# A change to a kernel

A Trainium2 kernel in raw Bass. Each change is traced through the code before it is run; then its result is given, and at the end why.

## The inputs

The reference program's inputs, by name, type and shape:

~~~text
L0_attn_x: float32 [1, 2048, 128]
L0_attn_norm_in_w: float32 [128]
L0_attn_conv_w: float32 [128, 1, 4]
L0_attn_conv_b: float32 [128]
L0_attn_Wq: float32 [128, 512]
L0_attn_Wk: float32 [128, 512]
L0_attn_Wv: float32 [128, 512]
L0_attn_Wo: float32 [512, 128]
L0_attn_Wspike: float32 [128, 512]
L0_attn_Wau: float32 [128, 64]
L0_attn_bau: float32 [64]
L0_attn_Wad: float32 [64, 512]
L0_attn_bad: float32 [512]
L0_attn_alpha_spike: float32 [1, 8, 64]
L0_attn_Wbeta: float32 [128, 8]
L0_attn_bbeta: float32 [8]
L0_attn_beta_spike: float32 [1, 8, 64]
L0_attn_head_norm_w: float32 [8, 64]
L0_attn_Wu1: float32 [128, 64]
L0_attn_bu1: float32 [64]
L0_attn_Wu2: float32 [64, 128]
L0_attn_bu2: float32 [128]
L0_attn_ff_norm_w: float32 [128]
L0_attn_Wff1: float32 [128, 512]
L0_attn_Wff3: float32 [128, 512]
L0_attn_Wff2: float32 [512, 128]
L0_ffn_w1: float32 [128, 512]
L0_ffn_b1: float32 [512]
L0_ffn_w2: float32 [512, 128]
L0_ffn_b2: float32 [128]
L0_c: float32 [1, 128]
L0_wmod: float32 [128, 768]
L1_attn_wq: float32 [128, 128]
L1_attn_wk: float32 [128, 128]
L1_attn_wv: float32 [128, 128]
L1_attn_wo: float32 [128, 128]
L1_ffn_ln_gamma: float32 [128]
L1_ffn_ln_beta: float32 [128]
L1_ffn_fc1_q: int32 [128, 512]
L1_ffn_fc1_scales: float32 [1, 512]
L1_ffn_fc1_bias: float32 [512]
L1_ffn_fc2_q: int32 [512, 128]
L1_ffn_fc2_scales: float32 [4, 128]
L1_ffn_fc2_bias: float32 [128]
L1_c: float32 [1, 128]
L1_wmod: float32 [128, 768]
~~~

## The kernel

This version passes the check below. Parts that the changes do not touch are left out, as marked.

~~~python
from contextlib import ExitStack
import concourse.bass as bass
from concourse import mybir
F32 = mybir.dt.float32
I32 = mybir.dt.int32
U8 = mybir.dt.uint8
ALU = mybir.AluOpType
ACT = mybir.ActivationFunctionType
AX = mybir.AxisListType.X
P = 128
T, D = 2048, 128
NT = T // P
H, HD = 8, 64
# ... lines 14 to 23 left out
UPPER = [8, 16, 32, 64]
LEVELS = [1, 2, 4] + UPPER
# ... lines 26 to 28 left out
class Steps:
# ... lines 30 to 34 left out
    def at(self, name, i=0):
        return i * len(self.names) + self.index[name] + self.credit
    def before(self, name, i):
        return self.at(name, i) - len(self.names)
# ... lines 39 to 44 left out
def setup_phase(nc, m, a):
    with ExitStack() as ctx:
# ... lines 47 to 53 left out
        pool_done = ctx.enter_context(nc.semaphore("setup_pool_done"))
# ... lines 55 to 58 left out
        vec = steps("""
            eps c0 sum mean center var_sum norm c1 c2 c3
            ones_c g_neg g_max g_sign g_sign2 g_fin rows_c1 cols_c1
            h1 h hvar rms_in conv_w tap0 tap1 tap2 tap3 floor s1 s2 silu
            spike_beta masks first_neg flags states""" + " drive1 drive3 drive5 drive7 drive9 drive11 drive13 drive15")
# ... lines 64 to 83 left out
        def _(eng):
# ... lines 85 to 90 left out
            eng.affine_select(out=m.ident[:, :], in_=m.ident[:, :], compare_op=ALU.not_equal, fill=1.0,
                                   base=0, pattern=[[-1, P]], channel_multiplier=1).then_inc(pool_done, pool.one("ident"))
# ... lines 93 to 98 left out
            for k, (v, step, s) in enumerate(tables):
                nb = v.shape[1]
                eng.affine_select(out=v, in_=v, compare_op=ALU.is_ge, fill=0.0, base=0,
                                       pattern=[[-step, nb], [0, s]], channel_multiplier=1).then_inc(pool_done, pool.one(f"from{k}"))
                eng.wait_ge(pool_done, pool.at(f"from{k}"))
                eng.affine_select(out=v, in_=v, compare_op=ALU.is_ge, fill=0.0, base=s - 1,
                                       pattern=[[step, nb], [0, s]], channel_multiplier=-1).then_inc(pool_done, pool.one(f"upto{k}"))
                eng.wait_ge(pool_done, pool.at(f"upto{k}"))
            eng.affine_select(out=own, in_=own, compare_op=ALU.is_ge, fill=0.0, base=0,
# ... lines 108 to 275 left out
def spike_phase(nc, m):
    SURE = 3
    with ExitStack() as ctx:
# ... lines 279 to 288 left out
        def _(eng):
# ... lines 290 to 320 left out
            with eng.Fori(0, SURE) as _:
                a_pass()
            with eng.If(changed() > 0):
                with eng.Fori(0, NT - SURE) as _:
                    with eng.If(changed() > 0):
                        a_pass()
def delta_phase(nc, m):
    with ExitStack() as ctx:
        delta_tensors(nc, ctx, m)
        HALVES = "ab"
        names = {
            "tensor_back": " ".join(f"base{n}" for n in range(4))
            + "".join(f" up{s}{x}" for s in UPPER for x in HALVES) + " tra trb"
            + "".join(f" X{s}a X{s}b" + f" XTa{s} XTb{s}" for s in LEVELS[1:])
            + " seen kend solved out update",
            "scalar_back": "bt32a bt32b bt64a bt64b tra trb" + "".join(f" X{s}a X{s}b" for s in LEVELS[1:]) + " XT64a XT64b kend solved out",
            "vector_back": " ".join(f"base{n}" for n in range(4)) + " tt"
            + "".join(f" up{s}{x}" for s in UPPER for x in HALVES)
# ... lines 339 to 341 left out
            "scalar_front": "hh k q au_e zb_e zb_ln beta_e n_ln n_rt n_ln2 n_rec lift_p lift_n lift_up lift_all last v",
            "vector_front": "spikes au0 au1 au2 au z zfloor guard b1 b0 active log_a G mid"
            + "".join(f" lo{s} hi{s}" for s in UPPER) + " toend unit b3 beta_k kq_base"
            + "".join(f" kq{s}" for s in UPPER) + " kq_all k_end",
            "pool_front": "square push km_base" + "".join(f" km{s}" for s in UPPER),
        }
        pe, act, vec = (Steps(names[e + "_back"].split(), 1) for e in ("tensor", "scalar", "vector"))
        fpe, fact, fvec, fpool = (Steps(names[e + "_front"].split(), 1) for e in ("tensor", "scalar", "vector", "pool"))
# ... lines 350 to 355 left out
        vector_back = ctx.enter_context(nc.semaphore("vector_back"))
# ... lines 357 to 360 left out
        up_lift = {s: EX[:, n] for n, s in enumerate(UPPER)}
# ... lines 362 to 366 left out
        bt = {s: m.drive[:, :, :].rearrange("p c t -> p (c t)")[:, 1024 * n:1024 * n + 1024].rearrange("p (h t) -> p h t", t=P)
# ... lines 368 to 384 left out
        def _(eng):
            eng.sem_inc(pool_front, fpool.credit)
            def front(n):
                eng.wait_ge(scalar_front, fact.at("q", n))
                eng.wait_ge(tensor_front, fpe.before("qsum", n))
# ... lines 390 to 393 left out
                eng.wait_ge(scalar_front, fact.at("lift_n", n))
                eng.wait_ge(tensor_back, pe.before("base3", n))
                eng.tensor_tensor(m.km[:, :], m.beta_k[:, :], base_n, ALU.mult).then_inc(pool_front, fpool.one("km_base"))
                eng.wait_ge(scalar_front, fact.at("lift_up", n))
                for s in UPPER:
# ... lines 399 to 404 left out
            with eng.Fori(0, NT - 1) as i:
                front(i + 1)
        @block.scalar
        def _(eng):
            nc.scalar.preload_act_table_set("natural_log_exp_and_others")
            eng.sem_inc(scalar_front, fact.credit)
            eng.sem_inc(scalar_back, act.credit)
            def front_tokens(n):
                eng.wait_ge(tensor_front, fpe.before("v", n))
                eng.activation(m.hh_tile[:, :], m.hh[:, tok(n)], ACT.Copy).then_inc(scalar_front, fact.one("hh"))
            def front_kq(n):
                eng.wait_ge(tensor_front, fpe.at("k", n))
                eng.wait_ge(vector_front, fvec.before("kq_all", n))
                eng.wait_ge(pool_front, fpool.before("square", n))
                eng.activation(kq[:, 0, :], m.ps[:, 4, :], ACT.Copy).then_inc(scalar_front, fact.one("k"))
                eng.wait_ge(tensor_front, fpe.at("q", n))
                eng.activation(kq[:, 1, :], m.ps[:, 5, :], ACT.Copy).then_inc(scalar_front, fact.one("q"))
            def front_au(n):
                eng.wait_ge(vector_front, fvec.at("au0", n))
                eng.activation(m.au_e[:, :], m.au_x[:, :], ACT.Exp, scale=-1.0).then_inc(scalar_front, fact.one("au_e"))
            def front_gates(n):
                eng.wait_ge(vector_front, fvec.at("b0", n))
                eng.activation(zbf, zbf, ACT.Exp, scale=-1.0).then_inc(scalar_front, fact.one("zb_e"))
                eng.wait_ge(scalar_front, fact.at("zb_e", n))
                eng.activation(zbf, zbf, ACT.Ln, bias=1.0).then_inc(scalar_front, fact.one("zb_ln"))
            def front_beta(n):
                eng.wait_ge(scalar_front, fact.at("zb_ln", n))
                eng.wait_ge(vector_front, fvec.before("beta_k", n))
                eng.activation(m.beta[:, :], zb[:, 1, :], ACT.Exp, scale=-1.0).then_inc(scalar_front, fact.one("beta_e"))
            def front_norm1(n):
                eng.wait_ge(vector_front, fvec.at("guard", n))
                eng.activation(m.norm[:, :], m.norm[:, :], ACT.Ln).then_inc(scalar_front, fact.one("n_ln"))
            def front_norm2(n):
                eng.wait_ge(scalar_front, fact.at("n_ln", n))
                eng.activation(m.norm[:, :], m.norm[:, :], ACT.Exp, scale=0.5).then_inc(scalar_front, fact.one("n_rt"))
            def front_norm3(n):
                eng.wait_ge(scalar_front, fact.at("n_rt", n))
                eng.activation(m.norm[:, :], m.norm[:, :], ACT.Ln, bias=m.eps[:, 1:2]).then_inc(scalar_front, fact.one("n_ln2"))
                eng.wait_ge(scalar_front, fact.at("n_ln2", n))
                eng.activation(m.norm[:, :], m.norm[:, :], ACT.Exp, scale=-1.0).then_inc(scalar_front, fact.one("n_rec"))
            def front_lift2(n):
                eng.wait_ge(vector_front, fvec.at("mid", n))
                eng.activation(base_p, mid, ACT.Exp).then_inc(scalar_front, fact.one("lift_p"))
                eng.wait_ge(pool_front, fpool.before("km_base", n))
                eng.activation(base_n, mid, ACT.Exp, scale=-1.0).then_inc(scalar_front, fact.one("lift_n"))
            def front_lift(n):
                eng.wait_ge(vector_front, fvec.at("toend", n))
                eng.activation(EX[:, 0:5, :], EX[:, 0:5, :], ACT.Exp).then_inc(scalar_front, fact.one("lift_up"))
            def front_lift3(n):
                eng.activation(all_lift, gf, ACT.Exp).then_inc(scalar_front, fact.one("lift_all"))
            def front_late(n):
                eng.wait_ge(vector_back, vec.before("keep", n))
                eng.activation(m.last[:, :].unsqueeze(2), g3[:, :, P - 1:P], ACT.Exp).then_inc(scalar_front, fact.one("last"))
                eng.wait_ge(tensor_front, fpe.at("v", n))
                eng.wait_ge(vector_back, vec.before("rest", n))
                eng.activation(m.v[:, :], m.ps[:, 3, :], ACT.Copy).then_inc(scalar_front, fact.one("v"))
            def far_blocks(i):
                for n, x in enumerate(HALVES):
# ... lines 463 to 465 left out
                    eng.activation(bt[32][0:32, hs, 32:64], ps[0:32, :, 0, 0:32], ACT.Copy)
                    eng.activation(bt[32][64:96, hs, 96:128], ps[64:96, :, 0, 32:64], ACT.Copy).then_inc(scalar_back, act.one(f"bt32{x}"))
                for n, x in enumerate(HALVES):
# ... lines 469 to 471 left out
                    eng.activation(bt[64][0:HD, hs, HD:P], ps[0:HD, :, 0, :], ACT.Copy).then_inc(scalar_back, act.one(f"bt64{x}"))
            def transposed(i):
                for n, x in enumerate(HALVES):
                    eng.wait_ge(tensor_back, pe.at(f"tr{x}", i))
                    eng.activation(m.tm[:, 4 * n:4 * n + 4, :], m.ps[:, 4 + n, :].rearrange("p (h t) -> p h t", t=P), ACT.Copy).then_inc(scalar_back, act.one(f"tr{x}"))
            def join(i, s):
                for n, x in enumerate(HALVES):
# ... lines 479 to 481 left out
                    dst = head_halves(m.xf, s, hs, 0)
# ... lines 483 to 485 left out
            def last_join(i):
                join(i, 64)
                for n, x in enumerate(HALVES):
                    hs = slice(4 * n, 4 * n + 4)
                    eng.wait_ge(tensor_back, pe.at(f"XT{x}64", i))
                    eng.wait_ge(vector_back, vec.at(f"XT{x}32", i))
                    src = m.ps[0:HD, 6 + n, 256:512].rearrange("p (h c) -> p h c", h=4)
                    eng.activation(m.tt[0:HD, hs, HD:P], src, ACT.Copy, scale=-1.0).then_inc(scalar_back, act.one(f"XT64{x}"))
            def end_rows(i):
                eng.wait_ge(tensor_back, pe.at("kend", i))
                eng.activation(m.k_end_rows[:, :], m.ps[:, 4, :], ACT.Copy).then_inc(scalar_back, act.one("kend"))
            def solved_rows(i):
                eng.wait_ge(tensor_back, pe.at("solved", i))
                eng.activation(m.u_rows[:, :], m.ps[:, 5, :], ACT.Copy).then_inc(scalar_back, act.one("solved"))
# ... lines 500 to 506 left out
            front_au(0)
# ... lines 508 to 516 left out
            with eng.Fori(0, NT - 1) as i:
                front_tokens(i + 1)
                front_kq(i + 1)
                front_au(i + 1)
                far_blocks(i)
                transposed(i)
                join(i, 2)
                join(i, 4)
                join(i, 8)
                front_gates(i + 1)
                join(i, 16)
                front_beta(i + 1)
                front_norm1(i + 1)
                join(i, 32)
                front_norm2(i + 1)
                last_join(i)
                front_norm3(i + 1)
                end_rows(i)
                front_lift2(i + 1)
                solved_rows(i)
                front_lift(i + 1)
                front_lift3(i + 1)
                output(i)
                front_late(i + 1)
            far_blocks(NT - 1)
            transposed(NT - 1)
            for s in LEVELS[1:-1]:
                join(NT - 1, s)
            last_join(NT - 1)
            end_rows(NT - 1)
            solved_rows(NT - 1)
            output(NT - 1)
        @block.tensor
        def _(eng):
            eng.sem_inc(tensor_front, fpe.credit)
            eng.sem_inc(tensor_back, pe.credit)
            def head(h):
                return slice(HD * (h % 2), HD * (h % 2) + HD), slice(P * (h // 2), P * (h // 2) + P)
            def project(bank, w, rhs, rows=P):
# ... lines 556 to 564 stand in the diff
                eng.wait_ge(vector_back, vec.before("up64b", n))
                project(0, m.wad, m.au[:, :]).then_inc(tensor_front, fpe.one("drive_a"))
                eng.wait_ge(pool_front, fpool.at("square", n))
                eng.matmul(m.ps[:, 2, :], m.bd[:, :], square[:, 0:512], start=True, stop=True).then_inc(tensor_front, fpe.one("ksum"))
                eng.matmul(m.ps[:, 3, :], m.bd[:, :], square[:, 512:1024], start=True, stop=True).then_inc(tensor_front, fpe.one("qsum"))
                for c in range(NP):
                    o = m.ps[:, 1, c * P:c * P + P]
                    eng.matmul(o, m.beta_w[:, :, :].rearrange("p h k -> p (h k)")[:, c * P:c * P + P], m.hh[:, tok(n)], start=True, stop=False)
                    ins = eng.matmul(o, m.beta_s[:, c, :], m.spk[:, c, :], start=False, stop=True)
                ins.then_inc(tensor_front, fpe.one("beta"))
            def front_count(n):
                eng.wait_ge(vector_front, fvec.at("z", n))
                eng.matmul(m.ps[:, 0, :], m.bd[:, :], m.spk[:, :, :].rearrange("p c t -> p (c t)"), start=True, stop=True).then_inc(tensor_front, fpe.one("count"))
            def front_late(n):
                eng.wait_ge(vector_back, vec.before("rest", n))
# ... lines 580 to 586 stand in the diff
                eng.wait_ge(vector_back, vec.before("update", i))
                for n in range(4):
                    for j, h in enumerate(base_heads(n)):
# ... lines 590 to 595 stand in the diff
                    at = BANK_OF[s]
                    if s == 8:
                        eng.wait_ge(scalar_back, act.before("out", i))
                        if ahead:
                            eng.wait_ge(scalar_front, fact.at("q", i + 1))
                    if s == 16 and ahead:
                        eng.wait_ge(vector_front, fvec.at("au0", i + 1))
                    for n, x in enumerate(HALVES):
                        if s == 32:
                            eng.wait_ge(vector_back, vec.at(f"base{n}", i))
                        if s == 64:
                            eng.wait_ge(vector_back, vec.at(f"base{2 + n}", i))
                        for h in range(n, H, 2):
                            ks, cs = head(h)
                            half = slice(HD * (h // 2), HD * (h // 2) + HD)
                            ins = eng.matmul(m.ps[:, at + n, P * (h // 2):P * (h // 2) + P], up_lift[s][ks, cs], m.kq_up[s][ks, :, half], start=True, stop=True)
                        ins.then_inc(tensor_back, pe.one(f"up{s}{x}"))
                eng.wait_ge(vector_back, vec.at("tt", i))
                for n, x in enumerate(HALVES):
                    eng.wait_ge(vector_back, vec.at(f"up8{x}", i))
                    for h in range(4 * n, 4 * n + 4):
                        ins = eng.transpose(m.ps[:, 4 + n, P * (h % 4):P * (h % 4) + P], m.tt[:, h, :], m.ident[:, :])
                    ins.then_inc(tensor_back, pe.one(f"tr{x}"))
            def join(i, s):
                def cols(t, which):
                    return t.rearrange("p (b two s) -> p b two s", two=2, s=s)[:, :, which, :]
                for n, x in enumerate(HALVES):
                    if s == 2:
                        eng.wait_ge(scalar_back, act.at(f"tr{x}", i))
                    else:
                        eng.wait_ge(vector_back, vec.at(f"TX{x}{s // 2}", i))
                    for h in range(4 * n, 4 * n + 4):
                        ins = eng.matmul(m.ps[:, 4 + n, HD * (h % 4):HD * (h % 4) + HD], bt[s][:, h, :], cols(m.tm[:, h, :], 0), start=True, stop=True)
                    ins.then_inc(tensor_back, pe.one(f"X{s}{x}"))
                for n, x in enumerate(HALVES):
                    eng.wait_ge(scalar_back, act.at(f"X{s}{x}", i))
                    if s > 2:
                        eng.wait_ge(vector_back, vec.at(f"XT{x}{s // 2}", i))
                    else:
                        eng.wait_ge(vector_back, vec.at(f"up16{x}", i))
                    for h in range(4 * n, 4 * n + 4):
                        eng.matmul(m.ps[:, 6 + n, HD * (h % 4):HD * (h % 4) + HD], m.tt[:, h, :], cols(m.xf[:, h, :], 0), start=True, stop=True)
                    for h in range(4 * n, 4 * n + 4):
                        ins = eng.matmul(m.ps[:, 6 + n, 256 + HD * (h % 4):256 + HD * (h % 4) + HD], m.xf[:, h, :], cols(m.tt[:, h, :], 1), start=True, stop=True)
                    ins.then_inc(tensor_back, pe.one(f"XT{x}{s}"))
            def last_join(i):
# ... lines 642 to 654 stand in the diff
                for h in range(H):
                    ks, cs = head(h)
                    ins = eng.matmul(m.ps[:, 2 + h % 2, HD * (h // 2):HD * (h // 2) + HD], m.kq_all[ks, 0, cs], m.state[ks, h // 2, :], start=True, stop=True)
                ins.then_inc(tensor_back, pe.one("seen"))
                for c in range(NP):
                    ins = eng.transpose(m.ps[:, 4, c * P:c * P + P], m.k_end[:, c * P:c * P + P], m.ident[:, :])
                ins.then_inc(tensor_back, pe.one("kend"))
            def solve(i):
                eng.wait_ge(vector_back, vec.at("rest", i))
                eng.wait_ge(scalar_back, act.at("XT64b", i))
# ... lines 665 to 676 stand in the diff
                ins.then_inc(tensor_back, pe.one("out"))
                for h in range(H):
                    e = HD * (h % 2)
                    ins = eng.matmul(m.ps[e:e + HD, 0, HD * (h // 2):HD * (h // 2) + HD], m.k_end_rows[:, HD * h:HD * h + HD],
                                     m.u_rows[:, HD * h:HD * h + HD], start=True, stop=True)
                ins.then_inc(tensor_back, pe.one("update"))
# ... lines 683 to 695 stand in the diff
                join(i, 4)
                front_count(i + 1)
                join(i, 8)
                join(i, 16)
                join(i, 32)
                eng.wait_ge(vector_front, fvec.at("active", i + 1))
                last_join(i)
# ... lines 703 to 715 stand in the diff
            eng.sem_inc(vector_front, fvec.credit)
            eng.sem_inc(vector_back, vec.credit)
            eng.memset(m.state[:, :, :], 0.0)
            eng.memset(m.xf[:, :, :], 0.0)
            eng.memset(m.a_qk[:, :, :], 0.0)
            eng.memset(m.au[R:R + 1, :], 1.0).then_inc(m.chain_v, 1)
            eng.wait_ge(m.chain_v, 1)
            def front_spikes(n):
                u = m.mem[:, 1:P + 1, :].rearrange("p t (c n) -> p c n t", c=NP)[:, :, bass.ds(n, 1), :]
                eng.wait_ge(tensor_front, fpe.before("count", n))
                eng.wait_ge(pool_front, fpool.before("push", n))
                eng.tensor_scalar(m.spk[:, :, :].unsqueeze(2), u, 1.0, None, ALU.is_gt).then_inc(vector_front, fvec.one("spikes"))
                eng.wait_ge(tensor_front, fpe.at("au", n))
                eng.tensor_scalar(m.au_x[:, :], m.ps[0:R, 6, 0:P], m.bau[:, 0:1], FLOOR, ALU.add, ALU.max).then_inc(vector_front, fvec.one("au0"))
            def front_au(n):
                eng.wait_ge(scalar_front, fact.at("au_e", n))
                eng.tensor_scalar(m.au_e[:, :], m.au_e[:, :], 1.0, None, ALU.add).then_inc(vector_front, fvec.one("au1"))
                eng.wait_ge(vector_front, fvec.at("au1", n))
                eng.reciprocal(m.au_r[:, :], m.au_e[:, :]).then_inc(vector_front, fvec.one("au2"))
                eng.wait_ge(vector_front, fvec.at("au2", n))
                eng.tensor_tensor(m.au[0:R, :], m.au_x[:, :], m.au_r[:, :], ALU.mult).then_inc(vector_front, fvec.one("au"))
            def front_sums(n):
                eng.wait_ge(tensor_front, fpe.at("qsum", n))
                eng.tensor_scalar(m.norm[:, :], m.ps[:, 2:4, :].rearrange("p b c -> p (b c)"), 1e-19, None, ALU.max).then_inc(vector_front, fvec.one("guard"))
                eng.wait_ge(tensor_front, fpe.at("beta", n))
                eng.tensor_tensor(zb[:, 1, :].rearrange("p (c t) -> p c t", t=P), m.ps[:, 1, :].rearrange("p (c t) -> p c t", t=P),
                                  bc(m.beta_bias[:, :].unsqueeze(2), [P, NP, P]), ALU.add).then_inc(vector_front, fvec.one("b1"))
                eng.wait_ge(vector_front, fvec.at("b1", n))
                eng.tensor_scalar(zb[:, 1, :], zb[:, 1, :], BETA_FLOOR, None, ALU.max).then_inc(vector_front, fvec.one("b0"))
            def front_active(n):
                eng.wait_ge(tensor_front, fpe.at("count", n))
                eng.tensor_scalar(m.active[:, :], m.ps[:, 0, :], 0.5, None, ALU.is_gt).then_inc(vector_front, fvec.one("active"))
            def front_z(n):
                eng.wait_ge(tensor_front, fpe.at("drive_a", n))
                eng.wait_ge(pool_front, fpool.at("push", n))
                eng.tensor_tensor(zb[:, 0, :], m.ps[:, 0, :], m.push[:, :, :].rearrange("p c t -> p (c t)"), ALU.add).then_inc(vector_front, fvec.one("z"))
                eng.wait_ge(vector_front, fvec.at("z", n))
                eng.tensor_scalar(zb[:, 0, :], zb[:, 0, :], MIN_LOG_GATE, None, ALU.max).then_inc(vector_front, fvec.one("zfloor"))
            def front_exponents(n):
                eng.wait_ge(scalar_front, fact.at("zb_ln", n))
                eng.wait_ge(vector_front, fvec.at("active", n))
                eng.scalar_tensor_tensor(zb[:, 0, :], zb[:, 0, :], -1.0, m.active[:, :], ALU.mult, ALU.mult).then_inc(vector_front, fvec.one("log_a"))
                eng.wait_ge(scalar_front, fact.before("lift_all", n))
                eng.wait_ge(vector_front, fvec.at("log_a", n))
                eng.tensor_tensor_scan(gf, m.scan_keep[:, :, :].rearrange("p c t -> p (c t)"), zb[:, 0, :], 0.0, ALU.mult, ALU.add).then_inc(vector_front, fvec.one("G"))
                eng.wait_ge(vector_front, fvec.at("G", n))
                gb = gf.rearrange("p (b s) -> p b s", s=BASE)
                eng.tensor_tensor(mid.rearrange("p (b s) -> p b s", s=BASE), gb, bc(gb[:, :, BASE // 2 - 1:BASE // 2], [P, 512 // BASE, BASE]), ALU.subtract).then_inc(vector_front, fvec.one("mid"))
            def front_exponents2(n):
                eng.wait_ge(tensor_back, pe.before("up64b", n))
                for s in UPPER:
                    gs, xs = halves(gf, s), halves(up_lift[s], s)
                    split = bc(gs[:, :, 0, s - 1:s], [P, 256 // s, s])
                    eng.tensor_tensor(xs[:, :, 0, :], split, gs[:, :, 0, :], ALU.subtract).then_inc(vector_front, fvec.one(f"lo{s}"))
                    eng.tensor_tensor(xs[:, :, 1, :], gs[:, :, 1, :], split, ALU.subtract).then_inc(vector_front, fvec.one(f"hi{s}"))
                eng.tensor_tensor(end_lift.rearrange("p (c t) -> p c t", t=P), bc(g3[:, :, P - 1:P], [P, NP, P]), g3, ALU.subtract).then_inc(vector_front, fvec.one("toend"))
            def front_unit(n):
                eng.wait_ge(scalar_front, fact.at("n_rec", n))
                eng.tensor_tensor(kqf, kqf, m.norm[:, :], ALU.mult).then_inc(vector_front, fvec.one("unit"))
                eng.wait_ge(scalar_front, fact.at("beta_e", n))
                eng.tensor_tensor(m.beta[:, :], m.beta[:, :], m.active[:, :], ALU.mult).then_inc(vector_front, fvec.one("b3"))
                eng.wait_ge(vector_front, fvec.at("b3", n))
                eng.wait_ge(pool_front, fpool.before("km64", n))
                eng.tensor_tensor(m.beta_k[:, :], kq[:, 0, :], m.beta[:, :], ALU.mult).then_inc(vector_front, fvec.one("beta_k"))
# ... lines 780 to 788 stand in the diff
                    ins.then_inc(vector_front, fvec.one(f"kq{s}"))
            def front_late(n):
                eng.wait_ge(scalar_front, fact.at("lift_all", n))
                eng.wait_ge(tensor_back, pe.before("out", n))
                eng.wait_ge(vector_front, fvec.at("beta_k", n))
                eng.tensor_tensor(m.kq_all[:, :, :], kq[:, :, :], bc(all_lift.unsqueeze(1), [P, 2, 512]), ALU.mult).then_inc(vector_front, fvec.one("kq_all"))
                eng.tensor_tensor(m.k_end[:, :], m.beta_k[:, :], end_lift, ALU.mult).then_inc(vector_front, fvec.one("k_end"))
            def blocks(i):
                for n in range(4):
                    eng.wait_ge(tensor_back, pe.at(f"base{n}", i))
                    eng.memset(m.wait_word[:, n:n + 1], 0.0)
                    ps = m.ps[:, n, :].rearrange("p (h a t) -> p h a t", h=2, a=2)
                    hs = slice(4 * (n // 2) + n % 2, 4 * (n // 2) + 4, 2)
                    for s in LEVELS[:3]:
                        eng.copy_predicated(head_halves(bt[s], s, hs, 1), mask_of(s, 2),
                                            ps[:, :, 0, :].rearrange("p h (b two s) -> p h b two s", two=2, s=s)[:, :, :, 1, :])
                    eng.copy_predicated(m.a_qk[:, hs, :], bc(m.mask[:, 0:P].unsqueeze(1), [P, 2, P]), ps[:, :, 1, :]).then_inc(vector_back, vec.one(f"base{n}"))
                eng.wait_ge(vector_back, vec.at("base3", i))
                eng.scalar_tensor_tensor(m.tt[:, :, :], bt[1][:, :, :], -1.0, bc(m.ident[:, :].unsqueeze(1), [P, H, P]), ALU.mult, ALU.add).then_inc(vector_back, vec.one("tt"))
                for s in UPPER:
                    at = BANK_OF[s]
                    for n, x in enumerate(HALVES):
                        eng.wait_ge(tensor_back, pe.at(f"up{s}{x}", i))
                        ps = m.ps[:, at + n, :].rearrange("p (h a b s) -> p h a b s", h=4, a=2, s=s)
                        hs = slice(n, H, 2)
                        if s == 8:
                            eng.wait_ge(vector_back, vec.at("base3", i))
                        else:
                            eng.wait_ge(vector_back, vec.at(f"up{s // 2}{x}", i))
                        if s >= 32:
                            eng.wait_ge(scalar_back, act.at(f"bt{s}{x}", i))
                        if s == 64:
                            q = slice(0, HD)
                            ins = eng.tensor_copy(m.a_qk[q, hs, HD:P], ps[q, :, 1, 0, :])
                        elif s == 32:
                            eng.memset(m.wait_word[:, n:n + 1], 0.0)
                            ins = eng.copy_predicated(head_halves(m.a_qk, s, hs, 1), mask_of(s, 4), ps[:, :, 1, :, :])
                        else:
                            eng.tensor_tensor(head_halves(bt[s], s, hs, 1), ps[:, :, 0, :, :], mask_of(s, 4, m.maskf), ALU.mult)
                            ins = eng.copy_predicated(head_halves(m.a_qk, s, hs, 1), mask_of(s, 4), ps[:, :, 1, :, :])
                        ins.then_inc(vector_back, vec.one(f"up{s}{x}"))
            def join(i, s):
                for n, x in enumerate(HALVES):
                    hs = slice(4 * n, 4 * n + 4)
                    eng.wait_ge(tensor_back, pe.at(f"XT{x}{s}", i))
                    v = halves(m.tm[:, hs, :].rearrange("p h t -> p (h t)"), s)[:, :, 0, :]
                    if s > 2:
                        eng.wait_ge(vector_back, vec.at(f"TX{x}{s // 2}", i))
                    eng.tensor_tensor(v, v, m.ps[:, 6 + n, 0:256].rearrange("p (b s) -> p b s", s=s), ALU.subtract).then_inc(vector_back, vec.one(f"TX{x}{s}"))
                    v = halves(m.tt[:, hs, :].rearrange("p h t -> p (h t)"), s)[:, :, 1, :]
                    if s > 2:
                        eng.wait_ge(vector_back, vec.at(f"XT{x}{s // 2}", i))
                    else:
                        eng.wait_ge(vector_back, vec.at("tt", i))
                    eng.scalar_tensor_tensor(v, m.ps[:, 6 + n, 256:512].rearrange("p (b s) -> p b s", s=s), m.first_neg[:, LEVELS.index(s):LEVELS.index(s) + 1], v, ALU.mult, ALU.add).then_inc(vector_back, vec.one(f"XT{x}{s}"))
            def rest(i):
                eng.wait_ge(tensor_back, pe.at("seen", i))
                eng.wait_ge(scalar_front, fact.at("v", i))
                for e in range(2):
                    parity = [t.rearrange("p (c e v) -> p c e v", c=NP, e=2)[:, :, e, :] for t in (m.rest, m.v[:, :])]
                    ins = eng.tensor_tensor(parity[0], parity[1], m.ps[:, 2 + e, 0:256].rearrange("p (c v) -> p c v", c=NP), ALU.subtract)
                ins.then_inc(vector_back, vec.one("rest"))
            def state(i):
                eng.wait_ge(tensor_back, pe.at("out", i))
                eng.tensor_tensor(m.state[:, :, :], m.state[:, :, :], bc(m.last[:, :].unsqueeze(2), [P, NP, HD]), ALU.mult).then_inc(vector_back, vec.one("keep"))
                eng.wait_ge(tensor_back, pe.at("update", i))
                eng.wait_ge(vector_back, vec.at("keep", i))
                eng.tensor_tensor(m.state[:, :, :], m.state[:, :, :], m.ps[:, 0, 0:256].rearrange("p (c v) -> p c v", c=NP), ALU.add).then_inc(vector_back, vec.one("update"))
            eng.wait_ge(beta_bias, 1)
            eng.tensor_copy(m.beta_bias[:, :], m.ps[:, 7, 0:NP]).then_inc(beta_bias, 1)
            eng.wait_ge(beta_bias, 2)
            front_spikes(0)
            front_au(0)
            front_z(0)
            front_sums(0)
            front_active(0)
# ... lines 865 to 871 stand in the diff
                front_spikes(i + 1)
                blocks(i)
                front_au(i + 1)
                join(i, 2)
                front_z(i + 1)
                join(i, 4)
                front_sums(i + 1)
                join(i, 8)
                front_active(i + 1)
                join(i, 16)
                front_exponents(i + 1)
                join(i, 32)
# ... lines 884 to 891 stand in the diff
                join(NT - 1, s)
            rest(NT - 1)
            state(NT - 1)
def allocate(nc, ctx, m):
    def sb(name, shape, dt=F32):
        return ctx.enter_context(nc.sbuf_tensor(name, shape, dt))
    m.ps = ctx.enter_context(nc.psum_tensor("ps", [P, 8, 512], F32))
    m.chain_v = ctx.enter_context(nc.semaphore("blocks_cleared"))
    m.x = sb("x", [P, NT, D])
    m.h = sb("h", [P, NT, D])
    m.hh = sb("hh", [P, T])
    m.drive = sb("drive", [P, NP, T])
    m.mem = sb("mem", [P, P + 1, NP * NT])
    m.stats = sb("stats", [P, 96])
    m.c = sb("c", [P, 2]);
    m.mod_rows = sb("mod_rows", [P, 2, 6 * D]); m.mod_cols = sb("mod_cols", [P, 2, 6]); m.eps = sb("eps", [P, 2])
    m.conv_w = sb("conv_w", [P, KW]); m.conv_b = sb("conv_b", [P, 1]); m.norm_in = sb("norm_in", [P, 1])
    m.wq = sb("wq", [P, 512]); m.wk = sb("wk", [P, 512]); m.wv = sb("wv", [P, 512]);
    m.wau = sb("wau", [P, R]); m.bau = sb("bau", [R, 1]); m.wad = sb("wad", [R + 1, 512])
    m.aspike = sb("aspike", [P, NP]); m.bspike = sb("bspike", [P, NP]); m.wbeta = sb("wbeta", [P, H]); m.bbeta = sb("bbeta", [1, H])
    m.beta_w = sb("beta_w", [P, H, HD]); m.beta_b = sb("beta_b", [1, H, HD]); m.beta_s = sb("beta_s", [P, NP, P])
    m.ident = sb("ident", [P, P]); m.ones = sb("ones", [P, P]); m.bd = sb("bd", [P, P])
    n = P + HD * len(LEVELS)
    m.maskf = sb("maskf", [P, n]); m.mask = sb("mask", [P, n], U8); m.first_neg = sb("first_neg", [P, len(LEVELS)])
    m.scan_keep = sb("scan_keep", [P, NP, P])
    m.kept = sb("kept", [P, NP * NT]); m.diff = sb("diff", [P, NP, NT]); m.wide = sb("wide", [P, 32]); m.wide_t = sb("wide_t", [P, 32]); m.flag = sb("flag", [P, 32], I32)
def setup_tensors(nc, ctx, m):
    def sb(name, shape, dt=F32):
        return ctx.enter_context(nc.sbuf_tensor("setup_" + name, shape, dt))
    m.arena = sb("arena", [P, 6144])
    m.hist = sb("hist", [P, KW - 1 + T])
    m.c_wide = sb("c_wide", [P, 2, P])
    m.wmod = sb("wmod", [P, 2, 6 * D])
    m.scratch = sb("scratch", [P, 1024])
    m.wspike = sb("wspike", [P, 512])
def delta_tensors(nc, ctx, m):
    def sb(name, shape, dt=F32):
        return ctx.enter_context(nc.sbuf_tensor("delta_" + name, shape, dt))
    m.arena = sb("arena", [P, 5632])
    m.state = sb("state", [P, NP, HD]); m.wait_word = sb("wait_word", [P, 4]); m.last = sb("last", [P, NP]); m.beta_bias = sb("beta_bias", [P, NP])
# ... lines 932 to 936 left out
    m.kq_up = {s: sb(f"kq_up{s}", [P, 2, 256]) for s in UPPER}
    m.a_qk = sb("a_qk", [P, H, P]); m.tt = sb("tt", [P, H, P]); m.tm = sb("tm", [P, H, P]); m.xf = sb("xf", [P, H, P])
# ... lines 939 to 966 left out
def post_tensors(nc, ctx, m):
    def sb(name, shape, dt=F32):
        return ctx.enter_context(nc.sbuf_tensor("post_" + name, shape, dt))
# ... lines 970 to 1009 left out
def post_phase(nc, m, ins, out):
    with ExitStack() as ctx:
        post_tensors(nc, ctx, m)
        loads = post_sources(m, ins)
        def steps(names, ahead=0):
            return Steps(names.split(), rounds_ahead=ahead)
# ... lines 1016 to 1030 left out
        vec = steps("x_in h_in y_var yn g0 gu s0 gated y1 zvar z " + each("a{0}", 4)
                    + " y2 y2g x1" + norm_vec("n1") + " x2m x2" + norm_vec("n2")
                    + " " + "sc0 mx0 band sub0 "
                    + " ".join(f"sc{n} mx{n} sub{n} sum{n - 1} rec{n - 1} rm{n - 1} own{n - 1}" for n in range(1, GROUP))
                    + f" sum{GROUP - 1} rec{GROUP - 1} rm{GROUP - 1} own{GROUP - 1}"
                    + " hist x3m x3" + norm_vec("n3") + " h3m h3" + norm_vec("n4") + " "
# ... lines 1037 to 1048 left out
        pool_done = ctx.enter_context(nc.semaphore("post_pool_done"))
# ... lines 1050 to 1054 left out
        def _(eng):
# ... lines 1056 to 1058 left out
            with eng.Fori(0, NT // GROUP) as i:
# ... lines 1060 to 1063 left out
        def _(eng):
# ... lines 1065 to 1068 left out
            eng.affine_select(out=m.head_of[:, :], in_=m.head_of[:, :], compare_op=ALU.is_ge, fill=0.0, base=0,
                                   pattern=[[-D1, NH1]], channel_multiplier=1).then_inc(pre_pool_done, pre_pool.one("head_from"))
            eng.wait_ge(pre_pool_done, pre_pool.at("head_from"))
            eng.affine_select(out=m.head_of[:, :], in_=m.head_of[:, :], compare_op=ALU.is_ge, fill=0.0, base=D1 - 1,
                                   pattern=[[D1, NH1]], channel_multiplier=-1).then_inc(pre_pool_done, pre_pool.one("head_upto"))
            eng.wait_ge(pre_pool_done, pre_pool.at("head_upto"))
            for a in range(4):
                v = m.band[WIN * a:WIN * a + WIN, :, :]
                ins_ = eng.affine_select(out=v, in_=v, compare_op=ALU.is_gt, fill=NEG, base=0,
# ... lines 1078 to 1080 left out
            for a in range(4):
                v = m.band[WIN * a:WIN * a + WIN, :, :]
                ins_ = eng.affine_select(out=v, in_=v, compare_op=ALU.is_ge, fill=NEG, base=WIN,
# ... lines 1084 to 1088 left out
            with eng.Fori(0, NT // GROUP) as i:
# ... lines 1090 to 1100 left out
        def _(eng):
# ... lines 1102 to 1109 left out
            with eng.Fori(0, NT // GROUP) as i:
# ... lines 1111 to 1180 left out
        def _(eng):
# ... lines 1182 to 1200 left out
            with eng.Fori(0, NT // GROUP) as i:
# ... lines 1202 to 1295 left out
        def _(eng):
# ... lines 1297 to 1320 left out
            with eng.Fori(0, NT // GROUP) as i:
# ... lines 1322 to 1337 left out
                eng.wait_ge(vector_done, vec.before("x4", i))
# ... lines 1339 to 1444 left out
        a.ins = ins
# ... lines 1446 to 1457 left out
    arrays, ins = {}, {}
# ... lines 1459 to 1466 left out
        ins[name] = nc.dram_tensor(f"in_{name}", v.shape, mb.dt.from_np(v.dtype), kind="ExternalInput").ap()
# ... lines 1468 to 1471 left out
~~~

## The check

Each version is built for the chip and then run in the instruction-level simulator with its race detector on. The run must end, and the outputs must be finite and agree with the reference within bounds. A version can fail by a data race, a semaphore race, a deadlock, NaN or inf, wrong values, a read of memory that it has not written, or a refusal by the build. The simulator fills memory that was never written with NaN and refuses most reads of bytes that still belong to an earlier tile. The race detector takes semaphore waits and drains, with what follows from them, as order. Queue order serves between TensorE's matmuls and transposes, except in the row-tile case below; on another engine it does not order a compute instruction's write after an earlier compute instruction's read, whatever the distance. It also counts as data races, when nothing orders them, two engines on one PSUM bank and 32-partition quadrant, reads included; two matmuls from different row tiles of one tiling mode into one bank and quadrant; and two Pool instructions in which different Q7 cores both read or both write the same 16 partitions, the cores being counted from each operand's start partition. A wait on an engine's compute instruction covers its earlier compute instructions. Most reads of SBUF or PSUM bytes last written under another tensor's name are refused, padding included.

## Change 1, to the kernel above

~~~diff
--- before.py
+++ after.py
@@ -556,9 +556,12 @@
                 for c in range(NP):
                     ins = eng.matmul(m.ps[:, bank, c * P:c * P + P], w[:, c * P:c * P + P], rhs, start=True, stop=True)
                 return ins
-            def front_project(n):
+            def front_k(n):
                 project(4, m.wk, m.hh[:, tok(n)]).then_inc(tensor_front, fpe.one("k"))
+            def front_q(n):
                 project(5, m.wq, m.hh[:, tok(n)]).then_inc(tensor_front, fpe.one("q"))
+            def front_au(n):
+                eng.wait_ge(scalar_back, act.before("out", n))
                 eng.matmul(m.ps[0:R, 6, 0:P], m.wau[:, :], m.hh[:, tok(n)], start=True, stop=True).then_inc(tensor_front, fpe.one("au"))
             def front_sums(n):
                 eng.wait_ge(vector_front, fvec.at("au", n))
@@ -580,7 +583,7 @@
                 eng.wait_ge(scalar_front, fact.at("hh", n))
                 eng.wait_ge(vector_front, fvec.at("guard", n))
                 eng.matmul(m.ps[:, 3, :], m.hh_tile[:, :], m.wv[:, :], start=True, stop=True).then_inc(tensor_front, fpe.one("v"))
-            def blocks(i, ahead):
+            def base(i):
                 eng.wait_ge(vector_front, fvec.at("kq_base", i))
                 eng.wait_ge(pool_front, fpool.at("km_base", i))
                 eng.wait_ge(scalar_front, fact.at("v", i))
@@ -590,6 +593,7 @@
                         ks, cs = head(h)
                         ins = eng.matmul(m.ps[:, n, 256 * j:256 * j + 256], m.km[ks, cs], m.kq_base[ks, :, cs], start=True, stop=True)
                     ins.then_inc(tensor_back, pe.one(f"base{n}"))
+            def blocks(i, ahead):
                 for s in UPPER:
                     eng.wait_ge(vector_front, fvec.at(f"kq{s}", i))
                     eng.wait_ge(pool_front, fpool.at(f"km{s}", i))
@@ -642,13 +646,13 @@
                 for n, x in enumerate(HALVES):
                     eng.wait_ge(vector_back, vec.at(f"TX{x}32", i))
                     for h in range(4 * n, 4 * n + 4):
-                        ins = eng.matmul(m.ps[HD:P, 4 + n, HD * (h % 4):HD * (h % 4) + HD], bt[64][:, h, HD:P], m.tm[:, h, 0:HD], start=True, stop=True)
+                        ins = eng.matmul(m.ps[:, 4 + n, HD * (h % 4):HD * (h % 4) + HD], bt[64][:, h, :], m.tm[:, h, 0:HD], start=True, stop=True)
                     ins.then_inc(tensor_back, pe.one(f"X64{x}"))
                 for n, x in enumerate(HALVES):
                     eng.wait_ge(scalar_back, act.at(f"X64{x}", i))
                     eng.wait_ge(vector_back, vec.at(f"XT{x}32", i))
                     for h in range(4 * n, 4 * n + 4):
-                        ins = eng.matmul(m.ps[0:HD, 6 + n, 256 + HD * (h % 4):256 + HD * (h % 4) + HD], m.xf[:, h, 0:HD], m.tt[:, h, HD:P], start=True, stop=True)
+                        ins = eng.matmul(m.ps[:, 6 + n, 256 + HD * (h % 4):256 + HD * (h % 4) + HD], m.xf[:, h, :], m.tt[:, h, HD:P], start=True, stop=True)
                     ins.then_inc(tensor_back, pe.one(f"XT{x}64"))
             def state1(i):
                 eng.wait_ge(vector_front, fvec.at("k_end", i))
@@ -665,12 +669,12 @@
                 for h in range(H):
                     ins = eng.matmul(m.ps[:, 5, HD * h:HD * h + HD], m.tt[:, h, :], m.rest[:, HD * h:HD * h + HD], start=True, stop=True)
                 ins.then_inc(tensor_back, pe.one("solved"))
-            def state2(i):
-                eng.wait_ge(scalar_back, act.at("solved", i))
+            def seen_by_q(i):
                 for h in range(H):
                     ks, cs = head(h)
                     o = m.ps[:, 6 + h % 2, HD * (h // 2):HD * (h // 2) + HD]
                     eng.matmul(o, m.kq_all[ks, 1, cs], m.state[ks, h // 2, :], start=(h < 2), stop=False)
+            def state2(i):
                 for h in range(H):
                     o = m.ps[:, 6 + h % 2, HD * (h // 2):HD * (h // 2) + HD]
                     ins = eng.matmul(o, m.a_qk[:, h, :], m.u_rows[:, HD * h:HD * h + HD], start=False, stop=(h >= H - 2))
@@ -683,13 +687,18 @@
             for c in range(NP):
                 ins = eng.matmul(m.ps[:, 7, c:c + 1], m.beta_b[:, :, :].rearrange("p h k -> p (h k)")[:, c * P:c * P + P], m.ones[0:1, 0:1], start=True, stop=True)
             ins.then_inc(beta_bias, 1)
-            front_project(0)
+            front_k(0)
+            front_q(0)
+            front_au(0)
             front_sums(0)
             front_count(0)
             front_late(0)
-            with eng.Fori(0, NT - 1) as i:
-                eng.wait_ge(scalar_back, act.before("out", i))
-                front_project(i + 1)
+            eng.wait_ge(scalar_front, fact.at("q", 0))
+            front_k(1)
+            front_q(1)
+            def chunk(i, last):
+                base(i)
+                front_au(i + 1)
                 blocks(i, True)
                 join(i, 2)
                 front_sums(i + 1)
@@ -703,13 +712,27 @@
                 state1(i)
                 solve(i)
                 front_late(i + 1)
+                eng.wait_ge(vector_back, vec.at("XTb32", i))
+                seen_by_q(i)
+                if not last:
+                    eng.wait_ge(scalar_back, act.at("kend", i))
+                    front_k(i + 2)
+                eng.wait_ge(scalar_back, act.at("solved", i))
+                if not last:
+                    front_q(i + 2)
                 state2(i)
+            with eng.Fori(0, NT - 2) as i:
+                chunk(i, False)
+            chunk(NT - 2, True)
+            base(NT - 1)
             blocks(NT - 1, False)
             for s in LEVELS[1:-1]:
                 join(NT - 1, s)
             last_join(NT - 1)
             state1(NT - 1)
             solve(NT - 1)
+            seen_by_q(NT - 1)
+            eng.wait_ge(scalar_back, act.at("solved", NT - 1))
             state2(NT - 1)
         @block.vector
         def _(eng):
@@ -780,9 +803,9 @@
                 eng.wait_ge(scalar_front, fact.at("lift_p", n))
                 eng.wait_ge(tensor_back, pe.before("base3", n))
                 eng.tensor_tensor(m.kq_base[:, :, :], kq[:, :, :], bc(base_p.unsqueeze(1), [P, 2, 512]), ALU.mult).then_inc(vector_front, fvec.one("kq_base"))
-            def front_upper(n):
+            def front_upper(n, levels):
                 eng.wait_ge(scalar_front, fact.at("lift_up", n))
-                for s in UPPER:
+                for s in levels:
                     for a in range(2):
                         ins = eng.tensor_tensor(m.kq_up[s][:, a, :].rearrange("p (b s) -> p b s", s=s), halves(kq[:, a, :], s)[:, :, 1, :],
                                                 halves(up_lift[s], s)[:, :, 1, :], ALU.mult)
@@ -865,7 +888,7 @@
             front_exponents(0)
             front_exponents2(0)
             front_unit(0)
-            front_upper(0)
+            front_upper(0, UPPER)
             front_late(0)
             eng.wait_ge(m.chain_v, 2)
             with eng.Fori(0, NT - 1) as i:
@@ -884,8 +907,9 @@
                 front_exponents2(i + 1)
                 rest(i)
                 front_unit(i + 1)
-                front_upper(i + 1)
+                front_upper(i + 1, UPPER[:2])
                 state(i)
+                front_upper(i + 1, UPPER[2:])
                 front_late(i + 1)
             blocks(NT - 1)
             for s in LEVELS[1:-1]:
~~~

### Trace

1. Hunks in order.
 - (a) `front_project` becomes `front_k` (bank 4), `front_q` (bank 5) and `front_au` (bank 6). `front_au` gains `wait_ge(scalar_back, act.before("out", n))`.
 - (b), (c) `blocks` is split: `base(i)` (banks 0-3) and the `UPPER` loop.
 - (d) `last_join`: X64 and XT64 write all 128 partitions of banks 4/5 and 6/7, and read all columns of `bt[64]` and `m.xf`.
 - (e) `seen_by_q` (banks 6, 7) leaves `state2`, and the `solved` wait leaves with it.
 - (f) Prologue: k, q, au of chunk 0, a wait on ACT `q` 0, then k(1), q(1). `chunk` runs base, au(i+1), blocks, and at its end `seen_by_q`, k(i+2), q(i+2), `state2`. The loop runs NT-2 trips, then one chunk without k/q, then the tail.
 - (g), (h), (i) Vector `front_upper` takes levels; 32 and 64 now follow `state(i)`.

2. Counts. `at(name, i)` is `i * len + index + credit` and `before` subtracts one `len`, so `before(x, n)` equals `at(x, n-1)`. `Steps(..., 1)` and `sem_inc(..., credit)` let n = 0 pass at once. The front code uses it this way: `front_late(n)` called with i+1 waits `vec.before("rest", n)`, which is rest(i).

3. Order of increments on `tensor_front`. Prologue: k0 q0 au0 ... v0 k1 q1. Trip i: au(i+1), drive_a, ksum, qsum, beta, count, v(i+1), k(i+2), q(i+2). The cyclic order is kept. With NT = 16, the loop covers i = 0..13 and issues k, q up to 15; `chunk(14, True)` issues none. The number of rounds agrees.

4. Can k(1) overwrite bank 4 while ACT still reads k(0)? `eng.wait_ge(scalar_front, fact.at("q", 0))` covers both copies, as ACT copies bank 4 before bank 5. Closed.

5. `base(0)` writes banks 0-3. It waits for `kq_base` 0, which Vector issues after its reads of banks 0, 1, 2 and 3 for chunk 0 (`z`, `b1`, `guard`, `active`), and for ACT `v` 0, the read of bank 3. Closed for the first trip.

6. `front_au(i + 1)` in `chunk(i)`. The question is which round of `out` it awaits. The removed loop lines were `eng.wait_ge(scalar_back, act.before("out", i))` and then `front_project(i + 1)`: the awaited round was out(i-1). The new wait is inside `front_au(n)` as `act.before("out", n)` with n = i+1. By step 2 that is `act.at("out", i)`.

7. Values for i = 0. n = 1: `before("out", 1)` = 1·len + index + credit − len = index + credit, the count after ACT's own `out` of round 0. `scalar_back` starts at credit, so nothing of the credit covers this; `out` is the last name of the `scalar_back` round, after bt32a ... kend, solved.

8. Who makes those increments? ACT's `solved` in round 0 waits for `pe.at("solved", 0)`, and `pe` solved is issued in `solve(0)`, later in `chunk(0)` than `front_au(1)`. ACT's `tra` waits for `pe.at("tra", 0)`, issued in `blocks(0)`, also later. The body of `output(i)` is left out, but `scalar_back` cannot climb past `tra`, much less to `out`, without those PE instructions.

9. Could PE pass the wait another way? Its stream is in order: base(0), then the wait, then the au matmul. The Trainium skill's TensorE page allows only weight loads to be pulled ahead, with matmuls kept in program order, and here the engine sits at a semaphore wait. ACT meanwhile does `front_tokens(1)`, then `front_kq(1)` (k1 and q1 exist), then `front_au(1)`, where it waits for Vector `au0` 1. Vector needs `fpe.at("au", 1)`. So PE waits for ACT out(0), ACT waits for Vector au0(1), and Vector waits for PE au(1). The cycle is closed on every schedule.

10. In the prologue `front_au(0)` waits `before("out", 0)` = index + credit − len, at most credit, and passes. The hang is therefore in the first loop trip, not before it.

11. Remaining places, d. Before X64 writes bank 4+n in the low quadrants too, `TX{x}32` follows PE's XT32, which awaited ACT X32. XT64 waits `XT{x}32`, Vector's last read of bank 6+n. `m.xf` is wholly zeroed and later written; `m.drive` behind `bt[64]` is written in setup under the same name, and the clearing lines are left out. Only `[0:HD]` of XT64 is read by ACT, so the new rows there go unused. No fault seen.

12. e. `seen_by_q` writes bank 6/7 while ACT could read XT64 in columns 256:512. `solve(i)` already waits `act.at("XT64b", i)`, and `rest` covers Vector's reads. Even heads use row half 0 in bank 6 and odd heads the other half in bank 7, so no bank takes both row tiles. `kq_all` is rewritten only after out(i), `state` likewise.

13. k(i+2) waits ACT `kend` (bank 4) and q(i+2) waits ACT `solved` (bank 5), each the bank's last reader of the round. The accumulation in banks 6/7 is untouched by these two.

14. g-i. `state(i)` before kq32/kq64 of i+1 waits for PE out(i) and update(i), neither of which needs those levels. `kq_up` reuse is covered by `pe.before("up64b", n)` in `front_exponents2`. No second cycle arises there.

15. Weighing. The other moves close; the au wait is off by one round and is certain in trip 0, before any later access could race. The forecast is a deadlock between TensorE, ScalarE and VectorE at `front_au(1)`.

Verdict before the run: it deadlocks (chance of passing: 3 in 100).

### Result

The version deadlocked.

~~~text
DeadlockException: Deadlock detected!
simulate(): machine quiescent with 7 timeline(s) still parked — deadlock:
  Core 0: ACT waits for DVE, DVE waits for PE, PE waits for ACT.
  The program has branches, so an instruction said to be still to come may never run.
  Core 0: ACT is stuck at I-2654 (Activation, kernel.py:424): vector_front (Sem113) is 67 and must be >= 68. DVE I-4146 (TensorScalarPtr, kernel.py:750) adds 1 on each pass of its loop, and DVE is stuck in that loop at I-4156; 32 more instructions would add to it.
  Core 0: DVE is stuck at I-4156 (TensorScalarPtr, kernel.py:752): tensor_front (Sem111) is 20 and must be >= 21. PE I-2978 (Matmult, kernel.py:565) would add 1, but comes 1 instruction after I-5943, where PE is stuck; 15 more instructions would add to it.
  Core 0: PE is stuck at I-5943 (FusedRegOps, just before kernel.py:565): scalar_back (Sem116) is 23 and must be >= 46. ACT I-2661 (Activation, kernel.py:467) would add 1, but comes 3 instructions after I-2654, where ACT is stuck; 45 more instructions would add to it.
  Core 0: PL is stuck at I-2555 (RegisterAlu, just before kernel.py:396): vector_front (Sem113) is 67 and must be >= 92. DVE I-4146 (TensorScalarPtr, kernel.py:750) adds 1 on each pass of its loop, and DVE is stuck in that loop at I-4156; 32 more instructions would add to it.
  ... the rest is left out
~~~

## Trying a fix

Steps 6 to 9 found it. PE's wait in `front_au(1)` needs `scalar_back` 46, out(0), but it is 23; ACT awaits `au0` (`vector_front` 68), DVE awaits `au` (`tensor_front` 21). The repair is to await out(i-1); placing it in `chunk` spares `front_au(0)` a negative round.

~~~diff
--- before.py
+++ after.py
@@ -562,5 +562,4 @@
                 project(5, m.wq, m.hh[:, tok(n)]).then_inc(tensor_front, fpe.one("q"))
             def front_au(n):
-                eng.wait_ge(scalar_back, act.before("out", n))
                 eng.matmul(m.ps[0:R, 6, 0:P], m.wau[:, :], m.hh[:, tok(n)], start=True, stop=True).then_inc(tensor_front, fpe.one("au"))
             def front_sums(n):
@@ -699,4 +698,5 @@
             def chunk(i, last):
                 base(i)
+                eng.wait_ge(scalar_back, act.before("out", i))
                 front_au(i + 1)
                 blocks(i, True)
~~~

In trip 0 the wait asks for 23, which the credit supplies; later it asks for out(i-1), ScalarE's last read of bank 6, whose producers precede the wait on TensorE. No increment moves. The risk is a race that the hang hid: `base(i)` now runs ahead of this wait, and `seen_by_q` and the k and q projections run early. Their printed waits cover the banks' readers, so a pass is likely. Chance of passing: 88 in 100.

The patched version passed the check.

The run confirms that the awaited round was the fault and that the other moves, run together with it, pass; the patched version was not run on a chip. The patch cures the fault and gives up no part of the change: `base(i)` still precedes the wait. `act.before("out", n - 1)` inside `front_au` names the same round. No hunk was tested alone, and the body of `output` is left out, so the forecast's cover for its reads is likely, not shown.

## Why change 1 failed

A wait may name only a round whose increments do not need work that the same engine issues behind it. The rule comes from in-order waits: work behind a wait is not issued until it passes. Which round is named follows from `before`, which takes one round off `at`. In the passing kernel `act.before("out", i)` stood ahead of `front_project(i + 1)` and named round i-1. A chip would hang too: the Trainium skill's page on debugging hangs names unsatisfiable semaphore waits as a cause.

The trace in hindsight. Steps 6 to 9 decided it, and they hold. The pass of the patched version settles, for the check, the doubts of steps 11 to 14 taken together, which name no second fault. Step 11 on the memory behind `bt[64]` rested on left-out lines. Step 8 needs no line of `output(i)`, since its argument stops at `tra`. The `index` base is left out too, but steps 7 and 10 hold with a base of 0 or 1; the printed 46 fits an index of 23 for `out`.

To carry over. When a wait moves from a loop body into a helper called with i + 1, recompute which round `before(name, n)` now names, and check whether that round's increments depend on work issued after the wait.
